# Rework of the conditional-mixing front end (block-diagonal weights, two half gathers, split first loads), the PSUM bank layout and the schedules of all engines

A Trainium2 kernel in raw Bass, reviewed for correctness before it was run.

## The reference

~~~python
import numpy as np
import jax
import jax.numpy as jnp
def _softmax(x, axis=-1):
    return jax.nn.softmax(x, axis=axis)
def _gelu(x):
    return jax.nn.gelu(x, approximate=True)
def _silu(x):
    return jax.nn.silu(x)
def _sigmoid(x):
    return jax.nn.sigmoid(x)
def _layernorm(x, axis=-1, eps=1e-05):
    m = jnp.mean(x, axis=axis, keepdims=True)
    v = jnp.var(x, axis=axis, keepdims=True)
    return (x - m) / jnp.sqrt(v + eps)
def _scatter_add(tgt, idx, src, axis=0):
    return tgt.at[idx].add(src)
def _segment_sum(src, seg, n):
    return jax.ops.segment_sum(src, seg, n)
kernel_name = 'mk_adaln_ffn_d1_seqx_r8_c01dde'
def setup_inputs(seed: int=0):
    np.random.seed(seed)
    _w = jnp.asarray
    def _rec_inputs():
        import jax
        import jax.numpy as jnp
        _rk = jax.random.key(seed)
        x = -7.109e-05 + 0.9999 * jax.random.normal(jax.random.fold_in(_rk, 1), (32, 32, 256), jnp.float32)
        _lenS = 32 - jax.random.randint(jax.random.fold_in(_rk, 7), (32,), 0, max(1, 32 // 4) + 1, jnp.int32)
        _lenS2 = 32 - jax.random.randint(jax.random.fold_in(_rk, 8), (32,), 0, max(1, 32 // 4) + 1, jnp.int32)
        itok_B_1_198 = jax.random.randint(jax.random.fold_in(_rk, 11), (32,), 1, 199, jnp.int32)
        return (x, itok_B_1_198)
    x, itok_B_1_198 = _rec_inputs()
    def _L0_cond_setup():
        import jax, jax.numpy as jnp
        import numpy as np
        B, C, T = (128, 32, 256)
        S, D = (200, 32)
        key = jax.random.key(seed)
        k1, k2, k3 = jax.random.split(key, 3)
        x = jax.random.normal(k1, (B, C, T), dtype=jnp.float32)
        conditions = jax.random.randint(k2, (B,), 0, S, dtype=jnp.int64)
        weights = jax.random.normal(k3, (S, C, D), dtype=jnp.float32) / jnp.sqrt(jnp.float32(C))
        return {'x': x, 'conditions': conditions, 'weights': weights}
    _L0_cond_all = _L0_cond_setup()
    _L0_cond_in = {k: v for k, v in _L0_cond_all.items() if k in ('weights',)}
    del _L0_cond_all
    def _L0_ffn_setup():
        import jax, jax.numpy as jnp
        import numpy as np
        def _sparsify_2to4(h):
            B, S, I = h.shape
            g = h.reshape(B, S, I // 4, 4)
            a = jnp.abs(g)
            _, idx = jax.lax.top_k(a, 2)
            pos = jnp.arange(4)
            mask = (pos == idx[..., 0:1]) | (pos == idx[..., 1:2])
            return (g * mask.astype(g.dtype)).reshape(B, S, I)
        key = jax.random.key(seed)
        k1, k2, k3, k4 = jax.random.split(key, 4)
        B, S, H, I = (4, 256, 256, 1024)
        x = jax.random.normal(k1, (B, S, H), dtype=jnp.float32)
        w_gate = jax.random.normal(k2, (H, I), dtype=jnp.float32) / np.sqrt(H)
        w_up = jax.random.normal(k3, (H, I), dtype=jnp.float32) / np.sqrt(H)
        w_down = jax.random.normal(k4, (I, H), dtype=jnp.float32) / np.sqrt(I)
        return {'x': x, 'w_gate': w_gate, 'w_up': w_up, 'w_down': w_down}
    _L0_ffn_all = _L0_ffn_setup()
    _L0_ffn_in = {k: v for k, v in _L0_ffn_all.items() if k in ('w_gate', 'w_up', 'w_down')}
    del _L0_ffn_all
    return {'x': x, 'itok_B_1_198': itok_B_1_198, 'L0_cond_weights': _L0_cond_in['weights'], 'L0_ffn_w_gate': _L0_ffn_in['w_gate'], 'L0_ffn_w_up': _L0_ffn_in['w_up'], 'L0_ffn_w_down': _L0_ffn_in['w_down']}
def reference(x, itok_B_1_198, L0_cond_weights, L0_ffn_w_gate, L0_ffn_w_up, L0_ffn_w_down):
    import jax
    import jax.numpy as jnp
    def _L0_cond_ref(x, conditions, weights):
        import jax, jax.numpy as jnp
        import numpy as np
        B, C, T = (128, 32, 256)
        S, D = (200, 32)
        w = weights[conditions]
        return jnp.einsum('bct,bcd->bdt', x, w)
    def _L0_ffn_ref(x, w_gate, w_up, w_down):
        import jax, jax.numpy as jnp
        import numpy as np
        def _sparsify_2to4(h):
            B, S, I = h.shape
            g = h.reshape(B, S, I // 4, 4)
            a = jnp.abs(g)
            _, idx = jax.lax.top_k(a, 2)
            pos = jnp.arange(4)
            mask = (pos == idx[..., 0:1]) | (pos == idx[..., 1:2])
            return (g * mask.astype(g.dtype)).reshape(B, S, I)
        h = jax.nn.silu(jnp.einsum('bsh,hi->bsi', x, w_gate)) * jnp.einsum('bsh,hi->bsi', x, w_up)
        h_sparse = _sparsify_2to4(h)
        return jnp.einsum('bsi,ih->bsh', h_sparse, w_down)
    x = x + _L0_ffn_ref(_L0_cond_ref(x, itok_B_1_198, L0_cond_weights), L0_ffn_w_gate, L0_ffn_w_up, L0_ffn_w_down)
    return x
_drawn_inputs = setup_inputs
def setup_inputs(seed=0):
    import zlib
    import numpy as np
    out = dict(_drawn_inputs(seed))
    spreads = {}
    factors = {}
    for name, (base, spread) in spreads.items():
        noise = np.random.default_rng([zlib.crc32(name.encode()), seed]).standard_normal(out[name].shape)
        drawn = base * np.exp(spread * noise) if base else spread * noise
        out[name] = jnp.asarray(drawn.astype(out[name].dtype))
    for name, factor in factors.items():
        out[name] = (out[name] * factor).astype(out[name].dtype)
    return out
~~~

## The kernel before

This version passed the check below.

~~~python
import concourse.bass as bass
from concourse import mybir
from contextlib import ExitStack
NQ = 2
M = 4
CHUNKS = 4
def adaln_ffn(nc: bass.Bass, x: bass.AP, x_t: bass.AP, cond: bass.AP, table: bass.AP,
              w_gate: bass.AP, w_up: bass.AP, w_down: bass.AP, out: bass.AP):
    f32 = mybir.dt.float32
    f32r = mybir.dt.float32r
    bf16 = mybir.dt.bfloat16
    ALU = mybir.AluOpType
    ACT = mybir.ActivationFunctionType
    P = 128
    i32 = mybir.dt.int32
    _, NG, T = x.shape
    C = D = 32
    D8 = D // CHUNKS
    NB = P // C
    B = NB * NG
    KT = T // P
    NH = 2
    TH = B * D // NH
    GH = NG // NH
    UNITS = [(half, q) for half in range(NH) for q in range(NQ)]
    PAIRS = len(UNITS) * M
    RING = 3
    WARM_START = 16
    LAST = len(UNITS) - 1
    SENT = 2
    assert UNITS == [(0, 0), (0, 1), (1, 0), (1, 1)]
    ACC_PAIR = 13
    HI, LO = 0, 1
    ctx = ExitStack()
    with ctx:
        def sb(name, shape, dt):
            return ctx.enter_context(nc.sbuf_tensor(name, shape, dt))
        def sem(name):
            return ctx.enter_context(nc.semaphore(name))
        x_sb = sb("x_sb", [P, NG, T], f32)
        cond_sb = sb("cond_sb", [P, 2], i32)
        rows_sb = sb("rows_sb", [P, 1], i32)
        raw_w = [sb("gate_raw", [P, NQ, KT, M * P], f32), sb("up_raw", [P, NQ, KT, M * P], f32)]
        down_raw = sb("down_raw", [P, NQ, M * T], f32)
        w_hl = [sb("gate_hl", [P, 2, NQ, KT, M, P], f32r), sb("up_hl", [P, 2, NQ, KT, M, P], f32r)]
        down_hl = sb("down_hl", [P, 2, NQ, M, T], f32r)
        h_hl = sb("h_hl", [P, len(UNITS), 2, M, TH], f32r)
        y_hl = sb("y_hl", [P, 2, NH, KT, TH], f32r)
        warm = sb("warm", [P, TH], bf16)
        silu = sb("silu", [P, 3, TH], f32)
        h = sb("h", [P, 2, M, TH], f32)
        hs = [h[:, 0], h[:, 1], raw_w[1].rearrange("p q k n -> p (q k n)").rearrange("p (j t) -> p j t", j=M), h[:, 0]]
        a_even = sb("a_even", [P, M, TH], f32)
        a = [a_even[:], x_sb.rearrange("p g t -> p (g t)").rearrange("p (j t) -> p j t", j=M)]
        xt_sb = raw_w[0].rearrange("p q k n -> p (q k n)").rearrange("p (k t) -> p k t", k=KT)
        mix_row = h[:, 1, 0, 0:D8 * C]
        mix_w = h[:, 1, 1, 0:NG * D]
        far = sb("far", [P, 4, TH], bf16)
        near = sb("near", [P, 2, TH], bf16)
        sums = sb("sums", [P, M, TH], bf16)
        count = sb("count", [P, M, TH], bf16)
        banks = ctx.enter_context(nc.psum_tensor("banks", [P, 8, TH], f32))
        Y_BANK = 2
        y_banks = banks[:, Y_BANK:Y_BANK + KT]
        PLACES = [4, 6, 0]
        MIX_BANKS = [0, Y_BANK]
        MIX_PAIR = 3
        cond_in = sem("cond_in")
        x_in = [sem(f"x_in{i}") for i in range(NH)]
        w_in = [[sem(f"gate_in{q}") for q in range(NQ)], [sem(f"up_in{q}") for q in range(NQ)]]
        down_in = sem("down_in")
        gather_sent = sem("gather_sent")
        mix_in = sem("mix_in")
        rows_done = sem("rows_done")
        transposed = sem("transposed")
        mixed = sem("mixed")
        y_hi = sem("y_hi")
        y_lo = sem("y_lo")
        w_hi = sem("w_hi")
        w_lo = sem("w_lo")
        pair_done = sem("pair_done")
        silu_done = sem("silu_done")
        h_done = sem("h_done")
        abs_done = sem("abs_done")
        chain = sem("chain")
        masked = sem("masked")
        down_done = sem("down_done")
        out_done = sem("out_done")
        down_hi = sem("down_hi")
        h_hi = sem("h_hi")
        h_lo = sem("h_lo")
        h_neg = sem("h_neg")
        h_lo_sent = [[sem(f"h_lo_sent{u}{i}") for i in range(2)] for u in range(SENT)]
        down_neg = sem("down_neg")
        down_lo_sent = [sem(f"down_lo_sent{q}") for q in range(NQ)]
        warm_zero = sem("warm_zero")
        table_loaded = sem("table_loaded")
        xt_in = sem("xt_in")
        stored = sem("stored")
        block = ctx.enter_context(nc.Block())
        def place(n):
            return n % RING if n < MIX_PAIR else (n - MIX_PAIR + 1) % RING
        def gate_bank(n):
            return banks[:, PLACES[place(n)]]
        def up_bank(n):
            return banks[:, PLACES[place(n)] + 1]
        def mixed_y(half, k, end):
            y = banks[:, MIX_BANKS[half]:MIX_BANKS[half] + NB, 0:KT * P]
            return y.rearrange("p r (k n) -> p k r n", k=KT)[:, k:end]
        def split_y(part, half, k, end):
            return y_hl[:, part, half, k:end].rearrange("p k (r n) -> p k r n", r=NB)
        def down_bank(half, k):
            return y_banks[:, k] if half == 0 else (gate_bank(ACC_PAIR), up_bank(ACC_PAIR))[k]
        Y_PIECES = [(0, k, k + 1) for k in range(KT)] + [(1, 0, KT)]
        PIECES = [(0, w, k, k + 1) for w in range(2) for k in range(KT)] + \
                 [(q, w, 0, KT) for q in range(1, NQ) for w in range(2)]
        def pieces_until(q, w, k):
            return 1 + max(i for i, piece in enumerate(PIECES) if piece[:2] == (q, w) and piece[2] <= k)
        GATE_PIECES_END = PIECES.index((1, 0, 0, KT)) + 1
        OUTPUTS = [(half, k) for half in range(NH) for k in range(KT)]
        PARTS = [[(0, 2), (2, 4)]] * LAST + [[(j, j + 1) for j in range(M)]]
        def parts_until(u, j):
            return sum(len(p) for p in PARTS[:u]) + 1 + max(i for i, p in enumerate(PARTS[u]) if p[0] <= j)
        def raw_piece(q, w, k, end):
            return raw_w[w][:, q, k:end].rearrange("p k (j g) -> p k j g", j=M)
        @block.sync
        def _(sp):
            sp.dma_start(cond_sb[:], cond).then_inc(cond_in, 16)
            sp.dma_start(x_sb[:, 0:GH, :], x[:, 0:GH, :]).then_inc(x_in[0], 16)
            sp.dma_start(raw_w[0][:, 0], w_gate[:, 0]).then_inc(w_in[0][0], 16)
            sp.wait_ge(w_in[0][0], 16)
            sp.wait_ge(mix_in, 16)
            sp.dma_start(raw_w[1][:, 0], w_up[:, 0]).then_inc(w_in[1][0], 16)
            sp.wait_ge(w_in[1][0], 16)
            sp.dma_start(x_sb[:, GH:NG, :], x[:, GH:NG, :]).then_inc(x_in[1], 16)
            sp.dma_start(raw_w[0][:, 1], w_gate[:, 1]).then_inc(w_in[0][1], 16)
            sp.dma_start(raw_w[1][:, 1], w_up[:, 1]).then_inc(w_in[1][1], 16)
            sp.dma_start(down_raw[:], w_down).then_inc(down_in, 16)
            sp.wait_ge(w_hi, GATE_PIECES_END)
            sp.wait_ge(w_lo, GATE_PIECES_END)
            sp.dma_start(xt_sb, x_t).then_inc(xt_in, 16)
            for i, (half, k) in enumerate(OUTPUTS):
                cols = slice(half * TH, (half + 1) * TH)
                sp.wait_ge(out_done, i + 1)
                sp.dma_start(out[:, k, cols], xt_sb[:, k, cols]).then_inc(stored, 16)
            sp.wait_ge(stored, 16 * len(OUTPUTS))
        @block.gpsimd
        def _(pool):
            nc.gpsimd.memset(warm[:], 0.0).then_inc(warm_zero, 1)
            pool.wait_ge(rows_done, 1)
            nc.gpsimd.indirect_dma_start(
                out=mix_row, out_offset=None, in_=table,
                in_offset=bass.IndirectOffsetOnAxis(ap=rows_sb[:], axis=0),
                engine_sem=gather_sent,
            ).then_inc(mix_in, 16)
            def low_down(q):
                pool.wait_ge(down_neg, q + 1)
                pool.dma_start(down_hl[:, LO, q].rearrange("p j t -> p (j t)"), down_raw[:, q],
                               accum_op=ALU.add).then_inc(down_lo_sent[q], 16)
            def low_h(u, j, end):
                pool.wait_ge(h_neg, parts_until(u, j))
                pool.dma_start(h_hl[:, u, LO, j:end], hs[u][:, j:end],
                               accum_op=ALU.add).then_inc(h_lo_sent[u][j // 2], 16)
            low_down(0)
            low_down(1)
            for u in range(SENT):
                for j, end in PARTS[u]:
                    low_h(u, j, end)
        @block.scalar
        def _(act):
            def high_weights(q, w, k, end):
                act.wait_ge(w_in[w][q], 16)
                nc.scalar.activation(w_hl[w][:, HI, q, k:end], raw_piece(q, w, k, end), ACT.Copy).then_inc(w_hi, 1)
            def high_y(half, k, end):
                act.wait_ge(mixed, half + 1)
                nc.scalar.activation(split_y(HI, half, k, end), mixed_y(half, k, end), ACT.Copy).then_inc(y_hi, 1)
            def gate_silu(n):
                act.wait_ge(pair_done, n + 1)
                if n >= 3:
                    act.wait_ge(h_done, n - 2)
                nc.scalar.activation(silu[:, n % 3], gate_bank(n), ACT.Silu).then_inc(silu_done, 1)
            def absolute(n):
                u, j = divmod(n, M)
                act.wait_ge(h_done, n + 1)
                if j == 0 and u >= 2:
                    act.wait_ge(masked, M * (u - 2) + 1)
                nc.scalar.activation(a[u % 2][:, j], hs[u][:, j], ACT.Abs).then_inc(abs_done, 1)
            def high_down(q):
                act.wait_ge(down_in, 16)
                nc.scalar.activation(down_hl[:, HI, q].rearrange("p j t -> p (j t)"), down_raw[:, q],
                                     ACT.Copy).then_inc(down_hi, 1)
            def negative_down(q):
                act.wait_ge(down_in, 16)
                nc.scalar.activation(down_hl[:, LO, q].rearrange("p j t -> p (j t)"), down_raw[:, q],
                                     ACT.Copy, scale=-1.0).then_inc(down_neg, 1)
            def high_h(u, j, end):
                act.wait_ge(masked, M * u + end)
                nc.scalar.activation(h_hl[:, u, HI, j:end], hs[u][:, j:end], ACT.Copy).then_inc(h_hi, 1)
            def negative_h(u, j, end):
                act.wait_ge(masked, M * u + end)
                nc.scalar.activation(h_hl[:, u, LO, j:end], hs[u][:, j:end], ACT.Copy,
                                     scale=-1.0).then_inc(h_neg, 1)
            act.wait_ge(warm_zero, 1)
            nc.scalar.activation(silu[:, 0, 0:2], warm[:, 0:2], ACT.Silu).then_inc(table_loaded, 1)
            for piece in PIECES[:KT]:
                high_weights(*piece)
            for piece in Y_PIECES[:KT]:
                high_y(*piece)
            for piece in PIECES[KT:2 * KT]:
                high_weights(*piece)
            act.wait_ge(table_loaded, 1)
            gate_silu(0)
            gate_silu(1)
            high_weights(*PIECES[4])
            high_weights(*PIECES[5])
            gate_silu(2)
            high_y(*Y_PIECES[KT])
            absolute(0)
            absolute(1)
            gate_silu(3)
            absolute(2)
            absolute(3)
            gate_silu(4)
            gate_silu(5)
            high_down(0)
            absolute(4)
            gate_silu(6)
            absolute(5)
            negative_down(0)
            gate_silu(7)
            high_h(0, 0, 2)
            absolute(6)
            gate_silu(8)
            absolute(7)
            negative_h(0, 0, 2)
            high_h(0, 2, 4)
            negative_down(1)
            gate_silu(9)
            gate_silu(10)
            absolute(8)
            negative_h(0, 2, 4)
            gate_silu(11)
            absolute(9)
            absolute(10)
            high_h(1, 0, 2)
            negative_h(1, 0, 2)
            gate_silu(12)
            absolute(11)
            absolute(12)
            gate_silu(13)
            high_h(1, 2, 4)
            negative_h(1, 2, 4)
            absolute(13)
            gate_silu(14)
            gate_silu(15)
            high_down(1)
            absolute(14)
            high_h(2, 0, 2)
            absolute(15)
            high_h(2, 2, 4)
            high_h(3, 0, 1)
            high_h(3, 1, 2)
            high_h(3, 2, 3)
            high_h(3, 3, 4)
        @block.vector
        def _(dve):
            steps = [0]
            def step(instruction):
                steps[0] += 1
                instruction.then_inc(chain, 1)
            def settle():
                dve.wait_ge(chain, steps[0])
            def transpose_rows():
                dve.wait_ge(mix_in, 16)
                nc.vector.transpose(mix_w.rearrange("p (r e) -> p e r", e=D8),
                                    mix_row.rearrange("p (e c) -> p e c", e=D8)).then_inc(transposed, 1)
            def low_weights(i):
                q, w, k, end = PIECES[i]
                dve.wait_ge(w_in[w][q], 16)
                dve.wait_ge(w_hi, i + 1)
                nc.vector.tensor_tensor(w_hl[w][:, LO, q, k:end], raw_piece(q, w, k, end),
                                        w_hl[w][:, HI, q, k:end].bitcast(f32), ALU.subtract).then_inc(w_lo, 1)
            def low_y(i):
                half, k, end = Y_PIECES[i]
                dve.wait_ge(y_hi, KT if half == 0 else i + 1)
                nc.vector.tensor_tensor(split_y(LO, half, k, end), mixed_y(half, k, end),
                                        split_y(HI, half, k, end).bitcast(f32), ALU.subtract).then_inc(y_lo, 1)
            def product(n):
                u, j = divmod(n, M)
                dve.wait_ge(silu_done, n + 1)
                if u == 2:
                    dve.wait_ge(w_hi, len(PIECES))
                    dve.wait_ge(w_lo, len(PIECES))
                elif u == 3:
                    dve.wait_ge(h_lo_sent[0][j // 2], 16)
                nc.vector.tensor_tensor(hs[u][:, j], up_bank(n), silu[:, n % 3],
                                        ALU.mult).then_inc(h_done, 1)
            def compare(u, j):
                au = a[u % 2]
                dve.wait_ge(abs_done, M * u + j + 1)
                settle()
                if j == 1:
                    step(nc.vector.tensor_tensor(near[:, 0], au[:, 0], au[:, 1], ALU.is_ge))
                else:
                    step(nc.vector.tensor_tensor(far[:, j - 2::2], au[:, 0:2],
                                                 au[:, j:j + 1].broadcast_to([P, 2, TH]), ALU.is_ge))
                if j == 3:
                    step(nc.vector.tensor_tensor(near[:, 1], au[:, 2], au[:, 3], ALU.is_ge))
            def sum_up(u):
                settle()
                step(nc.vector.tensor_tensor(sums[:, 0:2], far[:, 0::2], far[:, 1::2], ALU.add))
                step(nc.vector.tensor_tensor(sums[:, 2:4], far[:, 0:2], far[:, 2:4], ALU.add))
            def tally(u):
                settle()
                if u >= 1:
                    dve.wait_ge(masked, M * u)
                step(nc.vector.tensor_tensor(count[:, 0::3], sums[:, 0::3], near[:], ALU.add))
                step(nc.vector.tensor_tensor(count[:, 1:3], sums[:, 1:3], near[:], ALU.subtract))
            KEEPS = [(ALU.is_ge, 2.0), (ALU.is_ge, 1.0), (ALU.is_le, 0.0), (ALU.is_le, 1.0)]
            def mask(u, j):
                op, bound = KEEPS[j]
                settle()
                nc.vector.scalar_tensor_tensor(hs[u][:, j], count[:, j], bound, hs[u][:, j],
                                               op, ALU.mult).then_inc(masked, 1)
            def low_h(u, j, end):
                dve.wait_ge(masked, M * u + end)
                dve.wait_ge(h_hi, parts_until(u, j))
                nc.vector.tensor_tensor(h_hl[:, u, LO, j:end], hs[u][:, j:end],
                                        h_hl[:, u, HI, j:end].bitcast(f32), ALU.subtract).then_inc(h_lo, 1)
            def output(i):
                half, k = OUTPUTS[i]
                cols = slice(half * TH, (half + 1) * TH)
                dve.wait_ge(xt_in, 16)
                dve.wait_ge(down_done, i + 1)
                nc.vector.tensor_tensor(xt_sb[:, k, cols], down_bank(half, k), xt_sb[:, k, cols],
                                        ALU.add).then_inc(out_done, 1)
            dve.wait_ge(cond_in, 16)
            nc.vector.tensor_tensor(rows_sb[:], cond_sb[:, 0:1], cond_sb[:, 1:2], ALU.add).then_inc(rows_done, 1)
            transpose_rows()
            for i in range(KT):
                low_weights(i)
            for i in range(KT):
                low_y(i)
            for i in range(KT, 2 * KT):
                low_weights(i)
            product(0)
            product(1)
            low_weights(4)
            low_weights(5)
            product(2)
            low_y(KT)
            compare(0, 1)
            product(3)
            compare(0, 2)
            compare(0, 3)
            sum_up(0)
            product(4)
            product(5)
            tally(0)
            mask(0, 0)
            compare(1, 1)
            mask(0, 1)
            product(6)
            mask(0, 2)
            product(7)
            mask(0, 3)
            compare(1, 2)
            compare(1, 3)
            product(8)
            sum_up(1)
            tally(1)
            product(9)
            mask(1, 0)
            product(10)
            mask(1, 1)
            mask(1, 2)
            mask(1, 3)
            compare(2, 1)
            product(11)
            compare(2, 2)
            product(12)
            compare(2, 3)
            sum_up(2)
            product(13)
            tally(2)
            mask(2, 0)
            product(14)
            mask(2, 1)
            compare(3, 1)
            mask(2, 2)
            mask(2, 3)
            product(15)
            compare(3, 2)
            compare(3, 3)
            low_h(2, 0, 2)
            sum_up(3)
            low_h(2, 2, 4)
            tally(3)
            mask(3, 0)
            mask(3, 1)
            mask(3, 2)
            low_h(3, 0, 1)
            mask(3, 3)
            low_h(3, 1, 2)
            low_h(3, 2, 3)
            low_h(3, 3, 4)
            for i in range(len(OUTPUTS)):
                output(i)
        @block.tensor
        def _(pe):
            def warm_up(times):
                for _ in range(times):
                    nc.tensor.matmul(gate_bank(0), warm[:, 0:P], warm[:], start=True, stop=True)
            def mixing(half):
                pe.wait_ge(transposed, 1)
                pe.wait_ge(x_in[half], 16)
                if half > 0:
                    pe.wait_ge(y_lo, KT * half)
                    pe.wait_ge(h_done, 1)
                for k in range(KT):
                    for i in range(GH):
                        g = half * GH + i
                        for r in range(NB):
                            rows = slice(r * C, (r + 1) * C)
                            last = nc.tensor.matmul(mixed_y(half, k, k + 1)[:, 0, r, i * D:(i + 1) * D],
                                                    x_sb[rows, g, k * P:(k + 1) * P],
                                                    mix_w[rows, g * D:(g + 1) * D],
                                                    start=True, stop=True)
                last.then_inc(mixed, 1)
            def split_product(dst, w, q, half, j):
                terms = [(s, m, k) for s, ms in ((HI, (HI, LO)), (LO, (HI,))) for k in range(KT) for m in ms]
                for i, (s, m, k) in enumerate(terms):
                    if half == 0 and j == 0:
                        pe.wait_ge(w_hi if s == HI else w_lo, pieces_until(q, w, k))
                    if q == 0 and j == 0:
                        pe.wait_ge(y_hi if m == HI else y_lo, k + 1 if half == 0 else len(Y_PIECES))
                    last = nc.tensor.matmul(dst, w_hl[w][:, s, q, k, j], y_hl[:, m, half, k],
                                            start=i == 0, stop=i == len(terms) - 1)
                return last
            def first_gates():
                terms = [(s, HI, k) for k in range(KT) for s in (HI, LO)] + [(HI, LO, k) for k in range(KT)]
                for i, (s, m, k) in enumerate(terms):
                    pe.wait_ge(w_hi if s == HI else w_lo, pieces_until(0, 0, k))
                    pe.wait_ge(y_hi if m == HI else y_lo, k + 1)
                    for n in (0, 1):
                        nc.tensor.matmul(gate_bank(n), w_hl[0][:, s, 0, k, n], y_hl[:, m, 0, k],
                                         start=i == 0, stop=i == len(terms) - 1)
            def gate_up(n):
                u, j = divmod(n, M)
                half, q = UNITS[u]
                if n == MIX_PAIR + RING - 1:
                    pe.wait_ge(y_lo, len(Y_PIECES))
                elif n >= MIX_PAIR:
                    pe.wait_ge(h_done, n - RING + (2 if n < MIX_PAIR + RING - 1 else 1))
                for w, dst in ((0, gate_bank(n)), (1, up_bank(n))):
                    if w == 0 and n < 2:
                        continue
                    last = split_product(dst, w, q, half, j)
                last.then_inc(pair_done, 1)
            def down(u, k, members=range(M)):
                half, q = UNITS[u]
                pe.wait_ge(down_hi, q + 1)
                pe.wait_ge(down_lo_sent[q], 16)
                for j in members:
                    for m, s in ((HI, HI), (HI, LO), (LO, HI)):
                        if m == HI:
                            pe.wait_ge(h_hi, parts_until(u, j))
                        elif u < SENT:
                            pe.wait_ge(h_lo_sent[u][j // 2], 16)
                        else:
                            pe.wait_ge(h_lo, parts_until(u, j) - parts_until(SENT - 1, M - 1))
                        last = nc.tensor.matmul(down_bank(half, k), down_hl[:, s, q, j, k * P:(k + 1) * P],
                                                h_hl[:, u, m, j],
                                                start=(q, j, m, s) == (0, 0, HI, HI),
                                                stop=(q, j, m, s) == (NQ - 1, M - 1, LO, HI))
                if q == NQ - 1 and members[-1] == M - 1:
                    last.then_inc(down_done, 1)
            pe.wait_ge(warm_zero, 1)
            warm_up(WARM_START)
            mixing(0)
            first_gates()
            for n in range(PAIRS):
                if n == MIX_PAIR:
                    mixing(1)
                gate_up(n)
            pe.wait_ge(y_lo, len(Y_PIECES))
            for u in range(2):
                for k in range(KT):
                    down(u, k)
            pe.wait_ge(h_done, ACC_PAIR + 1)
            for k in range(KT):
                down(2, k)
            for k in range(KT):
                down(LAST, k)
def kernel(**inputs):
    import numpy as _np
    import concourse.bacc as _bacc
    from concourse import mybir as _mybir
    from concourse.bass_utils import run_bass_kernel_spmd as _run
    P = 128
    x = _np.asarray(inputs["x"])
    B, C, T = x.shape
    table = _np.asarray(inputs["L0_cond_weights"])
    S, _, D = table.shape
    table = table.reshape(S, C, CHUNKS, D // CHUNKS).transpose(2, 0, 3, 1).reshape(CHUNKS * S, -1)
    NB = P // C
    NH = 2
    cond = _np.asarray(inputs["itok_B_1_198"]).reshape(NH, NB, -1).transpose(1, 0, 2).reshape(NB, B // NB)
    cond = _np.broadcast_to(cond[:, :, None], (NB, B // NB, CHUNKS))
    first = _np.broadcast_to(_np.arange(CHUNKS, dtype=cond.dtype) * S, cond.shape)
    cond = _np.stack([cond.reshape(-1), first.reshape(-1)], axis=1)
    def columns(w):
        w = _np.asarray(w).reshape(T // P, P, NQ, P, M)
        return w.transpose(1, 2, 0, 4, 3).reshape(P, NQ, T // P, M * P)
    down = _np.asarray(inputs["L0_ffn_w_down"]).reshape(NQ, P, M * T).transpose(1, 0, 2)
    sent = {
        "x": x.reshape(NH, NB, B // NB // NH, C, T).transpose(1, 3, 0, 2, 4).reshape(P, B // NB, T),
        "x_t": x.reshape(B * C, T // P, P).transpose(2, 1, 0),
        "cond": cond,
        "table": table,
        "w_gate": columns(inputs["L0_ffn_w_gate"]),
        "w_up": columns(inputs["L0_ffn_w_up"]),
        "w_down": down,
    }
    nc = _bacc.Bacc("TRN2", target_bir_lowering=False, num_devices=1)
    arrays, args = {}, []
    for name, array in sent.items():
        array = _np.ascontiguousarray(array)
        arrays[f"in_{name}"] = array
        args.append(nc.dram_tensor(f"in_{name}", array.shape, _mybir.dt.from_np(array.dtype),
                                   kind="ExternalInput").ap())
    out = nc.dram_tensor("out", (P, T // P, B * D), _mybir.dt.float32, kind="ExternalOutput").ap()
    adaln_ffn(nc, *args, out)
    result = _run(nc, [arrays], core_ids=[0])
    return result.results[0]["out"].transpose(2, 1, 0).reshape(B, D, T)
~~~

## The change

The change replaces the many 32-row mixing matmuls by one full 128-row matmul per group and k. Each group's four condition matrices are laid on the diagonal of a 128×128 operand, built by multiplying the transposed rows with a block mask. The gather is split into two halves with eight chunks per matrix, and the first gate weights arrive in two DMAs, so that mixing and the first gate products can start earlier. PSUM becomes a plain ring of three gate/up pairs plus two banks for y, and the ACT and DVE programs are reordered to fit.

~~~diff
--- before.py
+++ after.py
@@ -2,9 +2,9 @@
 from concourse import mybir
 from contextlib import ExitStack
 NQ = 2
 M = 4
-CHUNKS = 4
+CHUNKS = 8
 def adaln_ffn(nc: bass.Bass, x: bass.AP, x_t: bass.AP, cond: bass.AP, table: bass.AP,
               w_gate: bass.AP, w_up: bass.AP, w_down: bass.AP, out: bass.AP):
     f32 = mybir.dt.float32
     f32r = mybir.dt.float32r
@@ -12,22 +12,23 @@
     ALU = mybir.AluOpType
     ACT = mybir.ActivationFunctionType
     P = 128
     i32 = mybir.dt.int32
-    _, NG, T = x.shape
+    _, _, GH, T = x.shape
+    NH = 2
+    NG = NH * GH
     C = D = 32
-    D8 = D // CHUNKS
+    D4 = D // CHUNKS
     NB = P // C
     B = NB * NG
     KT = T // P
-    NH = 2
     TH = B * D // NH
-    GH = NG // NH
     UNITS = [(half, q) for half in range(NH) for q in range(NQ)]
     PAIRS = len(UNITS) * M
     RING = 3
-    WARM_START = 16
+    WARM_START = 13
     LAST = len(UNITS) - 1
+    MIX_PAIR = 3
     SENT = 2
     assert UNITS == [(0, 0), (0, 1), (1, 0), (1, 1)]
     ACC_PAIR = 13
     HI, LO = 0, 1
@@ -37,10 +38,10 @@
             return ctx.enter_context(nc.sbuf_tensor(name, shape, dt))
         def sem(name):
             return ctx.enter_context(nc.semaphore(name))
         x_sb = sb("x_sb", [P, NG, T], f32)
-        cond_sb = sb("cond_sb", [P, 2], i32)
-        rows_sb = sb("rows_sb", [P, 1], i32)
+        cond_sb = sb("cond_sb", [P, 2 * NH], i32)
+        rows_sb = sb("rows_sb", [P, NH], i32)
         raw_w = [sb("gate_raw", [P, NQ, KT, M * P], f32), sb("up_raw", [P, NQ, KT, M * P], f32)]
         down_raw = sb("down_raw", [P, NQ, M * T], f32)
         w_hl = [sb("gate_hl", [P, 2, NQ, KT, M, P], f32r), sb("up_hl", [P, 2, NQ, KT, M, P], f32r)]
         down_hl = sb("down_hl", [P, 2, NQ, M, T], f32r)
@@ -52,28 +53,30 @@
         hs = [h[:, 0], h[:, 1], raw_w[1].rearrange("p q k n -> p (q k n)").rearrange("p (j t) -> p j t", j=M), h[:, 0]]
         a_even = sb("a_even", [P, M, TH], f32)
         a = [a_even[:], x_sb.rearrange("p g t -> p (g t)").rearrange("p (j t) -> p j t", j=M)]
         xt_sb = raw_w[0].rearrange("p q k n -> p (q k n)").rearrange("p (k t) -> p k t", k=KT)
-        mix_row = h[:, 1, 0, 0:D8 * C]
-        mix_w = h[:, 1, 1, 0:NG * D]
+        mix_row = h[:, 1, 0, 0:NH * D4 * C].rearrange("p (f n) -> p f n", f=NH)
+        mix_w = h[:, 1, 1, 0:NG * D].rearrange("p (g o d) -> p g o d", o=1, d=D)
+        mix_diag = h[:, 1, 2:4].rearrange("p m t -> p (m t)").rearrange(
+            "p (g b d) -> p g b d", g=NG, b=NB)
+        own_block = sb("own_block", [P, NB], f32)
         far = sb("far", [P, 4, TH], bf16)
         near = sb("near", [P, 2, TH], bf16)
         sums = sb("sums", [P, M, TH], bf16)
         count = sb("count", [P, M, TH], bf16)
-        banks = ctx.enter_context(nc.psum_tensor("banks", [P, 8, TH], f32))
-        Y_BANK = 2
-        y_banks = banks[:, Y_BANK:Y_BANK + KT]
-        PLACES = [4, 6, 0]
-        MIX_BANKS = [0, Y_BANK]
-        MIX_PAIR = 3
+        ring = [ctx.enter_context(nc.psum_tensor(f"bank{i}", [P, TH], f32)) for i in range(2 * RING)]
+        y_banks = ctx.enter_context(nc.psum_tensor("y_banks", [P, KT, TH], f32))
         cond_in = sem("cond_in")
         x_in = [sem(f"x_in{i}") for i in range(NH)]
-        w_in = [[sem(f"gate_in{q}") for q in range(NQ)], [sem(f"up_in{q}") for q in range(NQ)]]
+        w_in = [[None, sem("gate_in1")], [sem(f"up_in{q}") for q in range(NQ)]]
+        first_in = [sem(f"first_in{k}") for k in range(KT)]
         down_in = sem("down_in")
         gather_sent = sem("gather_sent")
-        mix_in = sem("mix_in")
+        mix_in = [sem(f"mix_in{i}") for i in range(NH)]
         rows_done = sem("rows_done")
+        blocks_marked = sem("blocks_marked")
         transposed = sem("transposed")
+        diag_done = sem("diag_done")
         mixed = sem("mixed")
         y_hi = sem("y_hi")
         y_lo = sem("y_lo")
         w_hi = sem("w_hi")
@@ -97,22 +100,16 @@
         table_loaded = sem("table_loaded")
         xt_in = sem("xt_in")
         stored = sem("stored")
         block = ctx.enter_context(nc.Block())
-        def place(n):
-            return n % RING if n < MIX_PAIR else (n - MIX_PAIR + 1) % RING
         def gate_bank(n):
-            return banks[:, PLACES[place(n)]]
+            return ring[2 * (n % RING)]
         def up_bank(n):
-            return banks[:, PLACES[place(n)] + 1]
-        def mixed_y(half, k, end):
-            y = banks[:, MIX_BANKS[half]:MIX_BANKS[half] + NB, 0:KT * P]
-            return y.rearrange("p r (k n) -> p k r n", k=KT)[:, k:end]
-        def split_y(part, half, k, end):
-            return y_hl[:, part, half, k:end].rearrange("p k (r n) -> p k r n", r=NB)
+            return ring[2 * (n % RING) + 1]
         def down_bank(half, k):
-            return y_banks[:, k] if half == 0 else (gate_bank(ACC_PAIR), up_bank(ACC_PAIR))[k]
+            return y_banks[:, k] if half == 0 else (gate_bank(ACC_PAIR), up_bank(ACC_PAIR))[k][:]
         Y_PIECES = [(0, k, k + 1) for k in range(KT)] + [(1, 0, KT)]
+        SPANS = [slice(0, 2), slice(2, 4), slice(4, 8)]
         PIECES = [(0, w, k, k + 1) for w in range(2) for k in range(KT)] + \
                  [(q, w, 0, KT) for q in range(1, NQ) for w in range(2)]
         def pieces_until(q, w, k):
             return 1 + max(i for i, piece in enumerate(PIECES) if piece[:2] == (q, w) and piece[2] <= k)
@@ -125,17 +122,17 @@
             return raw_w[w][:, q, k:end].rearrange("p k (j g) -> p k j g", j=M)
         @block.sync
         def _(sp):
             sp.dma_start(cond_sb[:], cond).then_inc(cond_in, 16)
-            sp.dma_start(x_sb[:, 0:GH, :], x[:, 0:GH, :]).then_inc(x_in[0], 16)
-            sp.dma_start(raw_w[0][:, 0], w_gate[:, 0]).then_inc(w_in[0][0], 16)
-            sp.wait_ge(w_in[0][0], 16)
-            sp.wait_ge(mix_in, 16)
-            sp.dma_start(raw_w[1][:, 0], w_up[:, 0]).then_inc(w_in[1][0], 16)
+            sp.dma_start(raw_w[0][:, 0, 0], w_gate[0, 0]).then_inc(first_in[0], 16)
+            sp.wait_ge(mix_in[0], 16)
+            for k in range(1, KT):
+                sp.dma_start(raw_w[0][:, 0, k], w_gate[0, k]).then_inc(first_in[k], 16)
+            sp.dma_start(raw_w[1][:, 0], w_up[0]).then_inc(w_in[1][0], 16)
             sp.wait_ge(w_in[1][0], 16)
-            sp.dma_start(x_sb[:, GH:NG, :], x[:, GH:NG, :]).then_inc(x_in[1], 16)
-            sp.dma_start(raw_w[0][:, 1], w_gate[:, 1]).then_inc(w_in[0][1], 16)
-            sp.dma_start(raw_w[1][:, 1], w_up[:, 1]).then_inc(w_in[1][1], 16)
+            sp.dma_start(x_sb[:, GH:NG, :], x[1]).then_inc(x_in[1], 16)
+            sp.dma_start(raw_w[0][:, 1], w_gate[1].rearrange("k p n -> p k n")).then_inc(w_in[0][1], 16)
+            sp.dma_start(raw_w[1][:, 1], w_up[1]).then_inc(w_in[1][1], 16)
             sp.dma_start(down_raw[:], w_down).then_inc(down_in, 16)
             sp.wait_ge(w_hi, GATE_PIECES_END)
             sp.wait_ge(w_lo, GATE_PIECES_END)
             sp.dma_start(xt_sb, x_t).then_inc(xt_in, 16)
@@ -146,14 +143,19 @@
             sp.wait_ge(stored, 16 * len(OUTPUTS))
         @block.gpsimd
         def _(pool):
             nc.gpsimd.memset(warm[:], 0.0).then_inc(warm_zero, 1)
+            nc.gpsimd.memset(own_block[:], 0.0).then_inc(blocks_marked, 1)
+            pool.wait_ge(blocks_marked, 1)
+            for b in range(NB):
+                nc.gpsimd.memset(own_block[b * C:(b + 1) * C, b:b + 1], 1.0).then_inc(blocks_marked, 1)
             pool.wait_ge(rows_done, 1)
-            nc.gpsimd.indirect_dma_start(
-                out=mix_row, out_offset=None, in_=table,
-                in_offset=bass.IndirectOffsetOnAxis(ap=rows_sb[:], axis=0),
-                engine_sem=gather_sent,
-            ).then_inc(mix_in, 16)
+            for half in range(NH):
+                nc.gpsimd.indirect_dma_start(
+                    out=mix_row[:, half], out_offset=None, in_=table,
+                    in_offset=bass.IndirectOffsetOnAxis(ap=rows_sb[:, half:half + 1], axis=0),
+                    engine_sem=gather_sent,
+                ).then_inc(mix_in[half], 16)
             def low_down(q):
                 pool.wait_ge(down_neg, q + 1)
                 pool.dma_start(down_hl[:, LO, q].rearrange("p j t -> p (j t)"), down_raw[:, q],
                                accum_op=ALU.add).then_inc(down_lo_sent[q], 16)
@@ -168,18 +170,18 @@
                     low_h(u, j, end)
         @block.scalar
         def _(act):
             def high_weights(q, w, k, end):
-                act.wait_ge(w_in[w][q], 16)
+                act.wait_ge(first_in[k] if (q, w) == (0, 0) else w_in[w][q], 16)
                 nc.scalar.activation(w_hl[w][:, HI, q, k:end], raw_piece(q, w, k, end), ACT.Copy).then_inc(w_hi, 1)
             def high_y(half, k, end):
-                act.wait_ge(mixed, half + 1)
-                nc.scalar.activation(split_y(HI, half, k, end), mixed_y(half, k, end), ACT.Copy).then_inc(y_hi, 1)
+                act.wait_ge(mixed, KT * half + end)
+                nc.scalar.activation(y_hl[:, HI, half, k:end], y_banks[:, k:end], ACT.Copy).then_inc(y_hi, 1)
             def gate_silu(n):
                 act.wait_ge(pair_done, n + 1)
                 if n >= 3:
                     act.wait_ge(h_done, n - 2)
-                nc.scalar.activation(silu[:, n % 3], gate_bank(n), ACT.Silu).then_inc(silu_done, 1)
+                nc.scalar.activation(silu[:, n % 3], gate_bank(n)[:], ACT.Silu).then_inc(silu_done, 1)
             def absolute(n):
                 u, j = divmod(n, M)
                 act.wait_ge(h_done, n + 1)
                 if j == 0 and u >= 2:
@@ -199,65 +201,65 @@
             def negative_h(u, j, end):
                 act.wait_ge(masked, M * u + end)
                 nc.scalar.activation(h_hl[:, u, LO, j:end], hs[u][:, j:end], ACT.Copy,
                                      scale=-1.0).then_inc(h_neg, 1)
+            act.dma_start(x_sb[:, 0:GH, :], x[0]).then_inc(x_in[0], 16)
             act.wait_ge(warm_zero, 1)
             nc.scalar.activation(silu[:, 0, 0:2], warm[:, 0:2], ACT.Silu).then_inc(table_loaded, 1)
-            for piece in PIECES[:KT]:
-                high_weights(*piece)
-            for piece in Y_PIECES[:KT]:
-                high_y(*piece)
+            for k in range(KT):
+                high_weights(*PIECES[k])
+                high_y(*Y_PIECES[k])
             for piece in PIECES[KT:2 * KT]:
                 high_weights(*piece)
             act.wait_ge(table_loaded, 1)
             gate_silu(0)
             gate_silu(1)
+            absolute(0)
             high_weights(*PIECES[4])
+            gate_silu(2)
+            absolute(1)
             high_weights(*PIECES[5])
-            gate_silu(2)
             high_y(*Y_PIECES[KT])
-            absolute(0)
-            absolute(1)
+            absolute(2)
             gate_silu(3)
-            absolute(2)
             absolute(3)
             gate_silu(4)
             gate_silu(5)
-            high_down(0)
             absolute(4)
+            negative_down(0)
             gate_silu(6)
             absolute(5)
-            negative_down(0)
             gate_silu(7)
             high_h(0, 0, 2)
             absolute(6)
+            absolute(7)
             gate_silu(8)
-            absolute(7)
             negative_h(0, 0, 2)
-            high_h(0, 2, 4)
             negative_down(1)
             gate_silu(9)
+            high_down(0)
+            high_h(0, 2, 4)
+            absolute(8)
             gate_silu(10)
-            absolute(8)
             negative_h(0, 2, 4)
+            absolute(9)
             gate_silu(11)
-            absolute(9)
+            high_down(1)
+            gate_silu(12)
             absolute(10)
+            absolute(11)
             high_h(1, 0, 2)
+            gate_silu(13)
+            absolute(12)
+            high_h(1, 2, 4)
+            gate_silu(14)
             negative_h(1, 0, 2)
-            gate_silu(12)
-            absolute(11)
-            absolute(12)
-            gate_silu(13)
-            high_h(1, 2, 4)
+            absolute(13)
             negative_h(1, 2, 4)
-            absolute(13)
-            gate_silu(14)
             gate_silu(15)
-            high_down(1)
             absolute(14)
+            absolute(15)
             high_h(2, 0, 2)
-            absolute(15)
             high_h(2, 2, 4)
             high_h(3, 0, 1)
             high_h(3, 1, 2)
             high_h(3, 2, 3)
@@ -269,32 +271,41 @@
                 steps[0] += 1
                 instruction.then_inc(chain, 1)
             def settle():
                 dve.wait_ge(chain, steps[0])
-            def transpose_rows():
-                dve.wait_ge(mix_in, 16)
-                nc.vector.transpose(mix_w.rearrange("p (r e) -> p e r", e=D8),
-                                    mix_row.rearrange("p (e c) -> p e c", e=D8)).then_inc(transposed, 1)
+            def transpose_rows(half):
+                dve.wait_ge(mix_in[half], 16)
+                groups = mix_w[:, half * GH:(half + 1) * GH].rearrange("p i o d -> p (i o d)")
+                nc.vector.transpose(groups.rearrange("p (r e) -> p e r", e=D4),
+                                    mix_row[:, half].rearrange("p (e c) -> p e c", e=D4)).then_inc(transposed, 1)
+            def diagonal(groups):
+                half, shape = groups.start // GH, [P, groups.stop - groups.start, NB, D]
+                dve.wait_ge(blocks_marked, 1 + NB)
+                dve.wait_ge(transposed, half + 1)
+                mark = own_block.rearrange("p (o b z) -> p o b z", o=1, z=1)
+                nc.vector.tensor_tensor(mix_diag[:, groups], mix_w[:, groups].broadcast_to(shape),
+                                        mark.broadcast_to(shape), ALU.mult).then_inc(diag_done, 1)
             def low_weights(i):
                 q, w, k, end = PIECES[i]
-                dve.wait_ge(w_in[w][q], 16)
+                dve.wait_ge(first_in[k] if (q, w) == (0, 0) else w_in[w][q], 16)
                 dve.wait_ge(w_hi, i + 1)
                 nc.vector.tensor_tensor(w_hl[w][:, LO, q, k:end], raw_piece(q, w, k, end),
                                         w_hl[w][:, HI, q, k:end].bitcast(f32), ALU.subtract).then_inc(w_lo, 1)
             def low_y(i):
                 half, k, end = Y_PIECES[i]
-                dve.wait_ge(y_hi, KT if half == 0 else i + 1)
-                nc.vector.tensor_tensor(split_y(LO, half, k, end), mixed_y(half, k, end),
-                                        split_y(HI, half, k, end).bitcast(f32), ALU.subtract).then_inc(y_lo, 1)
+                dve.wait_ge(mixed, KT * half + end)
+                dve.wait_ge(y_hi, i + 1)
+                nc.vector.tensor_tensor(y_hl[:, LO, half, k:end], y_banks[:, k:end],
+                                        y_hl[:, HI, half, k:end].bitcast(f32), ALU.subtract).then_inc(y_lo, 1)
             def product(n):
                 u, j = divmod(n, M)
                 dve.wait_ge(silu_done, n + 1)
                 if u == 2:
                     dve.wait_ge(w_hi, len(PIECES))
                     dve.wait_ge(w_lo, len(PIECES))
                 elif u == 3:
                     dve.wait_ge(h_lo_sent[0][j // 2], 16)
-                nc.vector.tensor_tensor(hs[u][:, j], up_bank(n), silu[:, n % 3],
+                nc.vector.tensor_tensor(hs[u][:, j], up_bank(n)[:], silu[:, n % 3],
                                         ALU.mult).then_inc(h_done, 1)
             def compare(u, j):
                 au = a[u % 2]
                 dve.wait_ge(abs_done, M * u + j + 1)
@@ -334,66 +345,69 @@
                 dve.wait_ge(down_done, i + 1)
                 nc.vector.tensor_tensor(xt_sb[:, k, cols], down_bank(half, k), xt_sb[:, k, cols],
                                         ALU.add).then_inc(out_done, 1)
             dve.wait_ge(cond_in, 16)
-            nc.vector.tensor_tensor(rows_sb[:], cond_sb[:, 0:1], cond_sb[:, 1:2], ALU.add).then_inc(rows_done, 1)
-            transpose_rows()
-            for i in range(KT):
-                low_weights(i)
-            for i in range(KT):
-                low_y(i)
+            nc.vector.tensor_tensor(rows_sb[:], cond_sb[:, 0:NH], cond_sb[:, NH:2 * NH], ALU.add).then_inc(rows_done, 1)
+            transpose_rows(0)
+            diagonal(SPANS[0])
+            diagonal(SPANS[1])
+            for k in range(KT):
+                low_weights(k)
+                low_y(k)
             for i in range(KT, 2 * KT):
                 low_weights(i)
             product(0)
             product(1)
+            transpose_rows(1)
+            diagonal(SPANS[2])
             low_weights(4)
+            product(2)
+            compare(0, 1)
             low_weights(5)
-            product(2)
             low_y(KT)
-            compare(0, 1)
             product(3)
             compare(0, 2)
             compare(0, 3)
+            product(4)
             sum_up(0)
-            product(4)
+            tally(0)
             product(5)
-            tally(0)
             mask(0, 0)
-            compare(1, 1)
+            product(6)
             mask(0, 1)
-            product(6)
             mask(0, 2)
             product(7)
+            compare(1, 1)
             mask(0, 3)
             compare(1, 2)
             compare(1, 3)
+            sum_up(1)
             product(8)
-            sum_up(1)
+            product(9)
             tally(1)
-            product(9)
             mask(1, 0)
             product(10)
             mask(1, 1)
+            compare(2, 1)
+            product(11)
             mask(1, 2)
             mask(1, 3)
-            compare(2, 1)
-            product(11)
+            product(12)
             compare(2, 2)
-            product(12)
             compare(2, 3)
+            product(13)
             sum_up(2)
-            product(13)
             tally(2)
             mask(2, 0)
+            compare(3, 1)
             product(14)
             mask(2, 1)
-            compare(3, 1)
             mask(2, 2)
-            mask(2, 3)
             product(15)
             compare(3, 2)
             compare(3, 3)
             low_h(2, 0, 2)
+            mask(2, 3)
             sum_up(3)
             low_h(2, 2, 4)
             tally(3)
             mask(3, 0)
@@ -409,25 +423,24 @@
         @block.tensor
         def _(pe):
             def warm_up(times):
                 for _ in range(times):
-                    nc.tensor.matmul(gate_bank(0), warm[:, 0:P], warm[:], start=True, stop=True)
+                    nc.tensor.matmul(ring[0][:], warm[:, 0:P], warm[:], start=True, stop=True)
             def mixing(half):
-                pe.wait_ge(transposed, 1)
                 pe.wait_ge(x_in[half], 16)
                 if half > 0:
                     pe.wait_ge(y_lo, KT * half)
-                    pe.wait_ge(h_done, 1)
                 for k in range(KT):
                     for i in range(GH):
                         g = half * GH + i
-                        for r in range(NB):
-                            rows = slice(r * C, (r + 1) * C)
-                            last = nc.tensor.matmul(mixed_y(half, k, k + 1)[:, 0, r, i * D:(i + 1) * D],
-                                                    x_sb[rows, g, k * P:(k + 1) * P],
-                                                    mix_w[rows, g * D:(g + 1) * D],
-                                                    start=True, stop=True)
-                last.then_inc(mixed, 1)
+                        span = [groups.start <= g < groups.stop for groups in SPANS].index(True)
+                        if k == 0 and g == SPANS[span].start:
+                            pe.wait_ge(diag_done, span + 1)
+                        last = nc.tensor.matmul(y_banks[:, k, i * P:(i + 1) * P],
+                                                x_sb[:, g, k * P:(k + 1) * P],
+                                                mix_diag[:, g].rearrange("p b d -> p (b d)"),
+                                                start=True, stop=True)
+                    last.then_inc(mixed, 1)
             def split_product(dst, w, q, half, j):
                 terms = [(s, m, k) for s, ms in ((HI, (HI, LO)), (LO, (HI,))) for k in range(KT) for m in ms]
                 for i, (s, m, k) in enumerate(terms):
                     if half == 0 and j == 0:
@@ -437,26 +450,24 @@
                     last = nc.tensor.matmul(dst, w_hl[w][:, s, q, k, j], y_hl[:, m, half, k],
                                             start=i == 0, stop=i == len(terms) - 1)
                 return last
             def first_gates():
-                terms = [(s, HI, k) for k in range(KT) for s in (HI, LO)] + [(HI, LO, k) for k in range(KT)]
+                terms = [(s, m, k) for k in range(KT) for s, m in ((HI, HI), (LO, HI), (HI, LO))]
                 for i, (s, m, k) in enumerate(terms):
                     pe.wait_ge(w_hi if s == HI else w_lo, pieces_until(0, 0, k))
                     pe.wait_ge(y_hi if m == HI else y_lo, k + 1)
                     for n in (0, 1):
-                        nc.tensor.matmul(gate_bank(n), w_hl[0][:, s, 0, k, n], y_hl[:, m, 0, k],
+                        nc.tensor.matmul(gate_bank(n)[:], w_hl[0][:, s, 0, k, n], y_hl[:, m, 0, k],
                                          start=i == 0, stop=i == len(terms) - 1)
             def gate_up(n):
                 u, j = divmod(n, M)
                 half, q = UNITS[u]
-                if n == MIX_PAIR + RING - 1:
-                    pe.wait_ge(y_lo, len(Y_PIECES))
-                elif n >= MIX_PAIR:
-                    pe.wait_ge(h_done, n - RING + (2 if n < MIX_PAIR + RING - 1 else 1))
+                if n >= RING:
+                    pe.wait_ge(h_done, n - RING + 1)
                 for w, dst in ((0, gate_bank(n)), (1, up_bank(n))):
                     if w == 0 and n < 2:
                         continue
-                    last = split_product(dst, w, q, half, j)
+                    last = split_product(dst[:], w, q, half, j)
                 last.then_inc(pair_done, 1)
             def down(u, k, members=range(M)):
                 half, q = UNITS[u]
                 pe.wait_ge(down_hi, q + 1)
@@ -504,22 +515,22 @@
     S, _, D = table.shape
     table = table.reshape(S, C, CHUNKS, D // CHUNKS).transpose(2, 0, 3, 1).reshape(CHUNKS * S, -1)
     NB = P // C
     NH = 2
-    cond = _np.asarray(inputs["itok_B_1_198"]).reshape(NH, NB, -1).transpose(1, 0, 2).reshape(NB, B // NB)
-    cond = _np.broadcast_to(cond[:, :, None], (NB, B // NB, CHUNKS))
-    first = _np.broadcast_to(_np.arange(CHUNKS, dtype=cond.dtype) * S, cond.shape)
-    cond = _np.stack([cond.reshape(-1), first.reshape(-1)], axis=1)
+    cond = _np.asarray(inputs["itok_B_1_198"]).reshape(NH, B // NB // NH, NB).transpose(2, 1, 0)
+    cond = _np.broadcast_to(cond[:, :, None], (NB, B // NB // NH, CHUNKS, NH))
+    first = _np.broadcast_to((_np.arange(CHUNKS, dtype=cond.dtype) * S)[:, None], cond.shape)
+    cond = _np.concatenate([cond, first], axis=-1).reshape(P, 2 * NH)
     def columns(w):
         w = _np.asarray(w).reshape(T // P, P, NQ, P, M)
-        return w.transpose(1, 2, 0, 4, 3).reshape(P, NQ, T // P, M * P)
+        return w.transpose(2, 1, 0, 4, 3).reshape(NQ, P, T // P, M * P)
     down = _np.asarray(inputs["L0_ffn_w_down"]).reshape(NQ, P, M * T).transpose(1, 0, 2)
     sent = {
-        "x": x.reshape(NH, NB, B // NB // NH, C, T).transpose(1, 3, 0, 2, 4).reshape(P, B // NB, T),
+        "x": x.reshape(NH, B // NB // NH, NB, C, T).transpose(0, 2, 3, 1, 4).reshape(NH, P, B // NB // NH, T),
         "x_t": x.reshape(B * C, T // P, P).transpose(2, 1, 0),
         "cond": cond,
         "table": table,
-        "w_gate": columns(inputs["L0_ffn_w_gate"]),
+        "w_gate": columns(inputs["L0_ffn_w_gate"]).transpose(0, 2, 1, 3),
         "w_up": columns(inputs["L0_ffn_w_up"]),
         "w_down": down,
     }
     nc = _bacc.Bacc("TRN2", target_bir_lowering=False, num_devices=1)
~~~

## The check

The check is the build for the chip, then a run in the instruction-level simulator with its race detector on. The run must end, and the outputs must be finite and agree with the reference within bounds. The ways it can end:

A. it passes
B. a data race: two accesses to the same memory (SBUF, PSUM or DRAM) that nothing orders, a PSUM bank conflict among them
C. a semaphore race: a wait that different increments can meet, or an increment or clear that is not ordered with a wait and can change what the wait sees
D. deadlock or hang: instructions wait on each other for ever, whether the build finds the cycle, the simulator stops, or the run times out
E. NaN or inf turns up in an output or on the way
F. wrong values: finite, but they differ from the reference by more than the check allows
G. a read of memory that was never written or still holds another tile's data, or an access out of bounds
H. the build refuses the kernel: no space, an operand or instruction that the hardware rules do not allow, or a check of the builder such as low-precision accumulation
I. the chip stops the program with an error

## The review, before the run

**Layout.** The host puts batch `half*16 + i*4 + r` at partition block r, group i, for both `x` and `cond`. Partition `r*32 + i*8 + chunk` gathers row `chunk*200 + cond`, at most 1598 of 1600, holding 4×32 floats. The transpose writes flat position `(i*8+chunk)*4+e = i*32+d`, which is right for `D4` = 4. The mixing output column is `i*128 + r*32 + d`, the batch-major order that `x_t` and the output use. `columns` now gives (q, p, k, n). The extra transpose for `w_gate` matches `w_gate[0, k]` and `"k p n -> p k n"`.

**Uninitialised reads.** `mix_row`, `mix_w` and `mix_diag` are written in full before use. The mask multiplies finite values, so no NaN arises. `own_block` is zeroed, Pool waits for 1, four quadrant-aligned memsets follow, and DVE waits for `1 + NB` = 5.

**Scratch inside `hs[1]`.**
- `product(4)` overwrites `mix_row`. DVE has already waited for `transposed` 2.
- `product(5)` overwrites `mix_w`. Its last reader is `diagonal(SPANS[2])`, which precedes mixing(1) through `diag_done` 3, and DVE has waited for `mixed` 4 in `low_y(KT)`.
- `product(6)` and `product(7)` overwrite `mix_diag`. The same `mixed` 4 covers the PE reads.
- DVE writes groups 2–3 of `mix_diag` while PE may read 0–1. The bytes are disjoint.
- `absolute(4)` overwrites `x_sb` after ACT itself waited for `mixed` 4.

**PSUM.** Six ring tensors of one bank plus two `y_banks` make exactly 8. The PSUM page of the Trainium skill asks that engines be kept apart by bank.
- `high_y(0)` reads bank k=0 while PE writes k=1. `low_y` follows `y_hi`.
- mixing(1) waits for `y_lo` 2, which implies both ACT reads.
- `gate_up(n)` waits for `h_done` n-2, so both readers of pair n-3 are done.
- `down` on y waits for `y_lo` 3. Half 1 uses ring[2] and ring[3] (13 % 3 = 1) after `h_done` 14, and no later pair lands there.
- The four `start=True` matmuls in one y bank use disjoint columns and never accumulate, so clearing `has_written` is harmless.

**Deadlock walk.**
- The start needs DMAs, the gather and `diag_done`. `first_gates` needs `w_lo`/`y_lo` 1 then 2, matching the new ACT and DVE interleave.
- mixing(1) needs `diag_done` 3, which comes after `product(1)`. PE has issued pairs 0–2 by then.
- ACT's `high_y(1)` waits for `mixed` 4. DVE has passed `product(1)` and `diagonal(SPANS[2])` without it.
- `compare(0, 1)` needs `abs_done` 2, and `absolute(1)` comes before `high_weights(*PIECES[5])`.
- `high_h(0, 0, 2)` needs `masked` 2. The intervening `product(6)` needs only silu 6, issued earlier.
- `product(8)` needs silu 8, after `absolute(7)`, which needs `product(7)`, already earlier on DVE.
- `product(12)` needs `h_lo_sent[0][0]`, fed by `negative_h(0, 0, 2)` after both `negative_down` calls, in Pool's order.
- `compare(3, 1)` needs `absolute(13)`, which follows `product(13)`. `low_h(2, 2, 4)` needs `masked` 12, and `mask(2, 3)` now precedes it.
- No cycle found.

**Reused DVE scratch.** `near` is rewritten by `compare(u, 1)` only after `tally(u-1)`, including `compare(3, 1)` after `tally(2)`. `far` follows `sum_up(u-1)`. `tally(3)` waits for `masked` 12. Counts of `h_hi`, `h_neg`, `abs_done` and `masked` still rise in index order.

**Build limits.** SBUF use is about 205 KiB against the roughly 208 KiB that the Trainium skill's SBUF page leaves usable. The diagonal `tensor_tensor` has three free dimensions, as the old `split_y` had. `w_in[0][0]` is `None`, and every use is guarded by `(q, w) == (0, 0)`.

**Numerics.** Mixing adds exact zeros. Only the gate term order for pairs 0 and 1 changed.

**Least trusted.** `engine_sem=gather_sent` is now shared by two gathers. Both come from Pool in order, no wait names that semaphore, and completion goes to separate `mix_in[half]`.

Chances: A 87, B 4, C 2, D 2, E 0.5, F 2, G 0.5, H 1.5, I 0.5.

Forecast: A

## The result

The version passed the check. It also gave the right result on a Trainium2 chip.

## Why

The version passes because the new layout and the new waits were changed together. The slips named below are not run.

**Two readers of the y banks.** In the earlier version each of the four mixing banks held both k slices, and `low_y` waited for both `y_hi` increments in half 0. Now each k has its own bank, through `y_banks[:, k:end]`, and of `y_hi` `low_y` waits only for `i + 1`. In half 0 the scalar engine may therefore read bank k=1 while the vector engine reads bank k=0. Keeping the old placement with the shorter wait could have put both readers in one bank.

**Refilling the y banks.** `mixing(1)` writes the banks that half 0 used. Its `pe.wait_ge(y_lo, KT * half)` waits for 2. Each `low_y` ran after its `y_hi`, so that count covers the scalar reads too. Before `down` reuses the banks, `pe.wait_ge(y_lo, len(Y_PIECES))` waits for 3.

**The ring.** Pair n takes over the banks of pair n-3. `pe.wait_ge(h_done, n - RING + 1)` waits for the product of pair n-3, which itself waited for its silu. Both readers are then done. For half 1, `down` uses the banks of pair 13, which are `ring[2]` and `ring[3]`. Pair 14 takes 4 and 5, pair 15 takes 0 and 1, so neither returns there.

**Scratch in `hs[1]`.** `mix_row`, `mix_w` and `mix_diag` lie in `h[:, 1]`, which `product(4)` to `product(7)` overwrite. `low_y(KT)` comes earlier on the vector engine and waits for `mixed` 4, the increment after the last mixing matmul. That matmul depends on `diag_done` 3, hence on the second transpose. Moving `product(4)` ahead of `transpose_rows(1)` would hang: it needs pair 4, which the tensor engine issues after `mixing(1)`, and `mixing(1)` waits for `diag_done` 3, which follows that transpose.

**The order of the programs.** On the tensor engine, `mixing(1)` stands after pairs 0 to 2. It waits for `diag_done` 3, which the vector engine gives after `product(1)`; that product needs no pair after pair 1. At the tail, `mask(2, 3)` stands after `low_h(2, 0, 2)` and before `low_h(2, 2, 4)`. The latter waits for `masked` 12, which `mask(2, 3)` itself supplies. With the two swapped, the vector engine would wait for its own later instruction.

**Split first loads.** The first gate weights have one semaphore per k. Both `high_weights` and `low_weights` select it with `first_in[k] if (q, w) == (0, 0)`, so the `None` left in `w_in` is never used. Changing only one of the two would have passed `None` to a wait.

**The numbers.** The mask is zeroed, then `pool.wait_ge(blocks_marked, 1)` orders the four memsets of 1.0 behind it. The reader waits for `1 + NB`, which is 5 and can be met only by all of them. Off-diagonal products are exact zeros, so the 128-row sum equals the old 32-row one. `cond`, `x` and the output all use batch `half*16 + i*4 + r`; permuting one alone would have given finite, wrong values.

**Not settled.** No run with a wait left out is shown, so it is not known which waits are strictly needed. The `mixed` wait in `low_y` may be redundant beside `y_hi`. Nothing shown tests whether sharing `gather_sent` between two gathers has a limit.

## On a chip

The check's race detector counts a PSUM bank conflict as a failure, but how fully it covers real engine timing is not shown. Two engines on one PSUM bank and quadrant at once are reported by the chip as an error, often with wrong data; this rests on the Trainium skill's page "PSUM — Partial Sum Buffer". The stated result closes this as far as a right answer on a Trainium2 chip can, but the number of chip runs is not shown.

## The review in hindsight

The forecast was right. The deciding steps were the bank-by-bank PSUM check, above all "mixing(1) waits for `y_lo` 2, which implies both ACT reads", and the walk over `hs[1]` that tied `product(4)` to `transposed` 2, and `product(5)`, `product(6)` and `product(7)` to `mixed` 4 in `low_y(KT)`. The deadlock walk also checked the moved mask at the tail: "`low_h(2, 2, 4)` needs `masked` 12, and `mask(2, 3)` now precedes it".

One thin place remains. The review notes that "`low_y` follows `y_hi`" but does not say that this wait was shortened from `KT` to `i + 1`, nor that moving each k to its own bank is what makes the shorter wait safe. That pairing is visible in the diff and was worth a line.

The place it trusted least, the shared `engine_sem=gather_sent`, did no harm. The data is waited for through separate `mix_in[half]` semaphores.

## What to carry to other kernels

When a change moves data to other PSUM banks and also shortens a wait, check the two together: the shorter wait may be safe only because of the new placement. When scratch lives inside a buffer that a later stage fills, find the last reader of each piece on every engine, and the wait by which the overwriting engine learns of it. After reordering engine programs, look for a wait on a count that the same engine supplies further down.
